# A change to a kernel

A Trainium2 kernel in Tile for eight cores. Each change is traced through the code before it is run; then its result is given, and at the end why.

## The inputs

From the reference program:

~~~python
kernel_name = 'mk_flamingo_gated_d1_seqx_r4_52eeda'
~~~

The reference program's inputs, by name, type and shape, before any split over the cores:

~~~text
x: bfloat16 [16, 256, 256]
ctx_768: bfloat16 [16, 256, 192]
g_xattn: bfloat16 [1]
g_ffn: bfloat16 [1]
L0_xattn_Wv: bfloat16 [128, 256]
L0_xattn_bv: bfloat16 [128]
L0_xattn_Wt: bfloat16 [128, 192]
L0_xattn_bt: bfloat16 [128]
L0_ffn_router_w: bfloat16 [256, 16]
L0_ffn_expert_bias: bfloat16 [16]
L0_ffn_shared_w1: bfloat16 [1, 256, 1024]
L0_ffn_shared_w2: bfloat16 [1, 256, 1024]
L0_ffn_shared_w3: bfloat16 [1, 1024, 256]
L0_ffn_routed_w1: bfloat16 [16, 256, 256]
L0_ffn_routed_w2: bfloat16 [16, 256, 256]
L0_ffn_routed_w3: bfloat16 [16, 256, 256]
~~~

## The kernel

This version passes the check below.

~~~python
from concourse import mybir
import concourse.bass as bass
import concourse.dve_ops as dve_ops
from concourse.kernels.custom_comms.operand import get_peer_info
from concourse.libnrt import PhysicalAddress, logical_to_physical_core_id
A = mybir.AluOpType
F = mybir.ActivationFunctionType
f32 = mybir.dt.float32
bf = mybir.dt.bfloat16
u32 = mybir.dt.uint32
i32 = mybir.dt.int32
f16 = mybir.dt.float16
ET = mybir.EngineType
B8 = ("core_a", "core_b", "hbm")
ROUND = 1.5 * 2.0 ** 34
def input_shard_spec():
    return {"x": (B8, None, None), "ctx_768": (B8, None, None)}
def kernel(tc, ins, outs):
    nc = tc.nc
    ins = {k: (v[:] if len(v.shape) == 1 else v[tuple([slice(None)] * len(v.shape))]) for k, v in ins.items()}
    from contextlib import ExitStack
    with ExitStack() as st:
        T, AC, V, G = nc.tensor, nc.scalar, nc.vector, nc.gpsimd
        W = st.enter_context(tc.sbuf_pool(name="w", bufs=1))
        S = st.enter_context(tc.sbuf_pool(name="s", bufs=1))
        R = st.enter_context(tc.sbuf_pool(name="r", bufs=3))
        GB = st.enter_context(tc.sbuf_pool(name="gb", bufs=2))
        Pall = W.tile([128, 16, 4, 512], bf, name="Pall")
        early = Pall[:, 11:16].rearrange("p e c t -> p (e c t)")
        used = [0]
        def front_tile(shape, dt):
            n = 1
            for d_ in shape[1:]:
                n *= d_
            n2 = n * (2 if dt == f32 else 1)
            ap = early[0:shape[0], used[0]:used[0] + n2]
            used[0] += n2
            if dt == f32:
                ap = ap.bitcast(f32)
            return ap.rearrange("p (a b) -> p a b", a=shape[1]) if len(shape) == 3 else ap
        pf_ctx = tc.psum_pool(name="pf", bufs=8)
        PF = pf_ctx.__enter__()
        creg = {et: tuple(eng.to_reg(i) for i in (1, 2, 512)) for et, eng in ((ET.PE, T), (ET.Activation, AC), (ET.DVE, V))}
        st.enter_context(tc.manual_schedule(engines={ET.PE, ET.Activation, ET.DVE, ET.Pool, ET.SP}))
        xb = S.tile([128, 4, 256], bf, name="xb")
        xv = ins["x"].rearrange("b s d -> (b s) d").rearrange("(c p) d -> p c d", p=128)
        cx = front_tile([128, 4, 192], bf)
        wt = S.tile([128, 192], bf, name="wt")
        wv = S.tile([128, 256], bf, name="wv")
        gg = S.tile([128, 2], bf, name="gg")
        bvt = S.tile([128, 2], bf, name="bvt")
        eb = S.tile([128, 16], bf, name="eb")
        wr = S.tile([128, 2, 16], bf, name="wr")
        nc.sync.dma_start(out=xb[:, 0:2, :], in_=xv[:, 0:2, :])
        nc.scalar.dma_start(out=cx[:].rearrange("p (b c) d -> p b (c d)", b=2), in_=ins["ctx_768"].rearrange("b (p c) d -> p b (c d)", c=2))
        nc.sync.dma_start(out=xb[:, 2:4, :], in_=xv[:, 2:4, :])
        nc.scalar.dma_start(out=wt[:], in_=ins["L0_xattn_Wt"])
        nc.sync.dma_start(out=bvt[:, 1:2], in_=ins["L0_xattn_bt"].unsqueeze(1))
        nc.scalar.dma_start(out=wv[:], in_=ins["L0_xattn_Wv"])
        nc.sync.dma_start(out=bvt[:, 0:1], in_=ins["L0_xattn_bv"].unsqueeze(1))
        nc.sync.dma_start(out=gg[:, 0:1], in_=ins["g_xattn"].unsqueeze(0).broadcast_to([128, 1]))
        nc.sync.dma_start(out=gg[:, 1:2], in_=ins["g_ffn"].unsqueeze(0).broadcast_to([128, 1]))
        onesb = S.tile([128, 128], bf, name="onesb")
        V.memset(onesb[:], 1.0)
        ident = S.tile([128, 128], bf, name="ident")
        G.affine_select(out=ident[:], in_=onesb[:], pattern=[[-1, 128]], compare_op=A.is_equal, fill=0.0, base=0, channel_multiplier=1)
        onesf = S.tile([128, 128], f32, name="onesf")
        V.memset(onesf[:], 1.0)
        zw = S.tile([128, 512], bf, name="zw")
        V.memset(zw[:], 0.0)
        nh = S.tile([128, 4], f32, name="nh")
        V.memset(nh[:], -0.5)
        dm = S.tile([128, 1], f32, name="dm")
        AC.activation(dm[:], nh[:, 0:1], F.Silu)
        G.dma_start(out=wr[:], in_=ins["L0_ffn_router_w"].rearrange("(k p) e -> p k e", p=128))
        G.dma_start(out=eb[:], in_=ins["L0_ffn_expert_bias"].unsqueeze(0).broadcast_to([128, 16]))
        sw1 = W.tile([128, 2, 1024], bf, name="sw1")
        sw2 = W.tile([128, 2, 1024], bf, name="sw2")
        sw3 = W.tile([128, 8, 256], bf, name="sw3")
        nc.sync.dma_start(out=sw1[:], in_=ins["L0_ffn_shared_w1"][0].rearrange("(k p) h -> p k h", p=128))
        nc.sync.dma_start(out=sw2[:], in_=ins["L0_ffn_shared_w2"][0].rearrange("(k p) h -> p k h", p=128))
        nc.sync.dma_start(out=sw3[:], in_=ins["L0_ffn_shared_w3"][0].rearrange("(k p) h -> p k h", p=128))
        rw = []
        for n in ("w1", "w2", "w3"):
            t = W.tile([128, 16 * 512], bf, name=f"r{n}")
            for g in range(4):
                nc.sync.dma_start(out=t[:, g * 2048:(g + 1) * 2048].rearrange("p (e k h) -> p e k h", e=4, k=2), in_=ins[f"L0_ffn_routed_{n}"][g * 4:(g + 1) * 4].rearrange("e (k p) h -> p e k h", p=128))
            rw.append(t)
        def pf():
            return PF.tile([128, 512], f32, name="pf", tag="pf")
        def pf16():
            return pf().bitcast(bf).rearrange("p (k t) -> p k t", k=2)
        def warm(n, w=512):
            p = pf()
            for _ in range(n):
                T.matmul(p[:, 0:w], onesb[:], zw[:, 0:w], start=True, stop=True)
        warm(4)
        ysb = [S.tile([128, 2, 512], bf, name=f"ysb{i}") for i in range(3)]
        wtT = S.tile([96, 2, 128], bf, name="wtT")
        wvT = S.tile([128, 2, 128], bf, name="wvT")
        cT = front_tile([96, 2, 512], bf)
        mv1 = S.tile([128, 4, 2], f32, name="mv1")
        st1 = S.tile([128, 4, 6], f32, name="st1")
        ve1 = S.tile([128, 4], f32, name="ve1")
        rs1 = S.tile([128, 4], f32, name="rs1")
        sum2 = S.tile([128, 4], f32, name="sum2")
        ssq2 = S.tile([128, 4], f32, name="ssq2")
        m2 = S.tile([128, 4], f32, name="m2")
        mm2 = S.tile([128, 4], f32, name="mm2")
        ve2 = S.tile([128, 4], f32, name="ve2")
        rs2 = S.tile([128, 4], f32, name="rs2")
        x1 = S.tile([128, 4, 256], f32, name="x1")
        xn = front_tile([128, 4, 256], bf)
        xT = front_tile([128, 2, 512], bf)
        vT = front_tile([128, 512], bf)
        v2 = front_tile([128, 512], bf)
        tT = front_tile([128, 512], bf)
        t2 = front_tile([128, 512], bf)
        hi = S.tile([128, 4, 256], bf, name="hi")
        lo = front_tile([128, 4, 256], bf)
        hT = S.tile([128, 2, 512], bf, name="hT")
        lT = front_tile([128, 2, 512], bf)
        nq = S.tile([128, 8], f32, name="nq")
        rtv = S.tile([128, 8], f32, name="rtv")
        si = S.tile([128, 4], f32, name="si")
        ga = S.tile([128, 4], f32, name="ga")
        tg = S.tile([128, 2], f32, name="tg")
        rth = S.tile([128, 2, 4], bf, name="rth")
        bvf = S.tile([128, 2], f32, name="bvf")
        dsb = front_tile([128, 4, 256], f32)
        xc = dsb
        junk = front_tile([128, 256], bf)
        def stats(b):
            h = slice(2 * b, 2 * b + 2)
            for c in (2 * b, 2 * b + 1):
                V.bn_stats(st1[:, c, :], xb[:, c, :])
            for c in (2 * b, 2 * b + 1):
                V.bn_aggr(mv1[:, c, :], st1[:, c, :])
            V.tensor_scalar(ve1[:, h], mv1[:, h, 1], 1e-5, None, A.add)
            G.tensor_tensor(rs1[:, h], ve1[:, h], nh[:, h], A.pow)
        def norms(i0, n, pn):
            h = slice(i0, i0 + n)
            V.tensor_scalar(nq[:, h], pn, 1e-37, None, A.max)
            G.tensor_tensor(rtv[:, h], nq[:, h], nh[:, 0:n], A.pow)
        def norm_x(b):
            for c in (2 * b, 2 * b + 1):
                V.tensor_scalar(xn[:, c, :], xb[:, c, :], mv1[:, c, 0:1], rs1[:, c:c + 1], A.subtract, A.mult)
        utri = S.tile([128, 128], bf, name="utri")
        kc = S.tile([1, 16], f32, name="kc")
        iote = S.tile([128, 4, 16], u32, name="iote")
        iot1 = S.tile([128, 512], f16, name="iot1")
        ebh = S.tile([128, 16], f32, name="ebh")
        iot8 = S.tile([128, 8, 8], f32, name="iot8")
        tok1 = S.tile([128, 2, 4], f32, name="tok1")
        stats(0)
        stats(1)
        G.memset(ysb[0][:], 0.0)
        pcs = {}
        def tcx(b):
            pcs[b] = pf16()
            for k in range(2):
                for i in range(2):
                    T.transpose(pcs[b][0:96, k, i * 128:(i + 1) * 128], cx[:, 2 * b + i, k * 96:(k + 1) * 96], ident[:])
        def cT_evac(b):
            bs = slice(b * 256, b * 256 + 256)
            AC.copy(cT[:, :, bs].rearrange("q k (p i) -> q k p i", i=2), pcs[b][0:96, :, 0:256].rearrange("q k (i p) -> q k p i", i=2))
        tcx(0)
        cT_evac(0)
        pw = pf().bitcast(bf)
        for k in range(2):
            T.transpose(pw[0:96, k * 128:(k + 1) * 128], wt[:, k * 96:(k + 1) * 96], ident[:])
        tcx(1)
        pw2 = pf().bitcast(bf)
        for k in range(2):
            T.transpose(pw2[:, k * 128:(k + 1) * 128], wv[:, k * 128:(k + 1) * 128], ident[:])
        norm_x(0)
        V.tensor_copy(bvf[:], bvt[:])
        AC.copy(wtT[:].rearrange("p k h -> p (k h)"), pw[0:96, 0:256])
        cT_evac(1)
        AC.copy(wvT[:].rearrange("p k h -> p (k h)"), pw2[:, 0:256])
        AC.activation(tg[:], gg[:], F.Tanh)
        def tmm(b):
            bs = slice(b * 256, b * 256 + 256)
            p = pf()[:, 0:256]
            for k in range(2):
                T.matmul(p, wtT[:, k, :], cT[:, k, bs], start=(k == 0), stop=(k == 1))
            AC.activation(t2[:, bs], p, F.Square, bias=bvf[:, 1:2])
            AC.activation(tT[:, bs], p, F.Identity, bias=bvf[:, 1:2])
        def norm(s_, b, i0):
            p = pf()[:, 0:2]
            for i in range(2):
                c = 2 * b + i
                T.matmul(p[:, i:i + 1], s_[:, c * 128:(c + 1) * 128], onesb[:, 0:1], start=True, stop=True)
            norms(i0, 2, p)
        def tnorm(b):
            norm(t2, b, 2 * b)
        def vnorm(b):
            norm(v2, b, 4 + 2 * b)
        prts = {}
        def rt_split(b):
            o = slice(2 * b, 2 * b + 2)
            V.tensor_copy(rth[:, 0, o], rtv[:, o])
            V.tensor_tensor(rth[:, 1, o], rtv[:, o], rth[:, 0, o], A.subtract)
            prts[b] = pf()[:, 0:256]
            for i_ in range(2):
                c = 2 * b + i_
                for i in range(2):
                    T.matmul(prts[b][:, i_ * 128:(i_ + 1) * 128], rth[:, i, c:c + 1].broadcast_to([128, 128]), ident[:], start=(i == 0), stop=(i == 1))
        pxs = {}
        def tx(b):
            pxs[b] = pf16()
            for i in range(2):
                for k in range(2):
                    T.transpose(pxs[b][:, k, i * 128:(i + 1) * 128], xn[:, 2 * b + i, k * 128:(k + 1) * 128], ident[:])
        pvs = {}
        def pv_(b):
            bs = slice(b * 256, b * 256 + 256)
            pvs[b] = pf()[:, 0:256]
            for k in range(2):
                T.matmul(pvs[b], wvT[:, k, :], xT[:, k, bs], start=(k == 0), stop=(k == 1))
            AC.activation(v2[:, bs], pvs[b], F.Square, bias=bvf[:, 0:1])
        def vT_evac(b):
            V.tensor_scalar(vT[:, b * 256:b * 256 + 256], pvs[b], bvf[:, 0:1], None, A.add)
        def dots(b):
            p = pf()
            for i in range(2):
                c = 2 * b + i
                T.matmul(p[:, i * 256:(i + 1) * 256], vT[:, c * 128:(c + 1) * 128], tT[:, b * 256:(b + 1) * 256], start=True, stop=True)
            AC.copy(dsb[:, 2 * b:2 * b + 2, :].rearrange("p c t -> p (c t)"), p[:])
        def xT_evac(b):
            V.tensor_copy(xT[:, :, b * 256:b * 256 + 256], pxs[b][:, :, 0:256])
        def scales(b):
            o = slice(2 * b, 2 * b + 2)
            h = slice(4 + 2 * b, 6 + 2 * b)
            V.scalar_tensor_tensor(si[:, o], nq[:, h], 1e8, rtv[:, h], A.mult, A.mult)
            V.tensor_scalar(ga[:, o], rtv[:, h], tg[:, 0:1], None, A.mult)
        def u_(c):
            b = c // 2
            V.scalar_tensor_tensor(dsb[:, c, :], prts[b], si[:, c:c + 1], dsb[:, c, :], A.min, A.mult)
        def x1_(c):
            V.scalar_tensor_tensor(x1[:, c, :], dsb[:, c, :], ga[:, c:c + 1], xb[:, c, :], A.mult, A.add, accum_out=sum2[:, c:c + 1])
            AC.activation(junk[:], x1[:, c, :], F.Square, accum_out=ssq2[:, c:c + 1])
        tx(0)
        tmm(0)
        xT_evac(0)
        norm_x(1)
        pv_(0)
        tx(1)
        tnorm(0)
        xT_evac(1)
        tmm(1)
        vT_evac(0)
        vnorm(0)
        tnorm(1)
        dots(0)
        rt_split(0)
        pv_(1)
        scales(0)
        u_(0)
        u_(1)
        vT_evac(1)
        vnorm(1)
        dots(1)
        rt_split(1)
        x1_(0)
        x1_(1)
        scales(1)
        G.affine_select(out=utri[:], in_=onesb[:], pattern=[[1, 128]], compare_op=A.is_ge, fill=0.0, base=0, channel_multiplier=-1)
        G.tensor_scalar(ebh[:], eb[:], 0.5, None, A.add)
        G.iota(iote[:], pattern=[[0, 4], [1, 16]], base=0, channel_multiplier=0)
        G.iota(kc[:], pattern=[[-2048, 16]], base=30720, channel_multiplier=0, allow_small_or_imprecise_dtypes=True)
        G.iota(iot1[:], pattern=[[1, 512]], base=1, channel_multiplier=0, allow_small_or_imprecise_dtypes=True)
        def lnstat(b):
            o = slice(2 * b, 2 * b + 2)
            V.scalar_tensor_tensor(mm2[:, o], sum2[:, o], -1.0 / 65536, sum2[:, o], A.mult, A.mult)
            V.tensor_scalar(m2[:, o], sum2[:, o], -1.0 / 256, None, A.mult)
            V.scalar_tensor_tensor(ve2[:, o], ssq2[:, o], 1.0 / 256, mm2[:, o], A.mult, A.add)
            V.tensor_scalar(ve2[:, o], ve2[:, o], 0.0, 1e-5, A.max, A.add)
            G.tensor_tensor(rs2[:, o], ve2[:, o], nh[:, o], A.pow)
            for c in (2 * b, 2 * b + 1):
                if b:
                    V.tensor_scalar(xc[:, c, :], x1[:, c, :], m2[:, c:c + 1], None, A.add)
                else:
                    AC.activation(xc[:, c, :], x1[:, c, :], F.Identity, bias=m2[:, c:c + 1])
        def hi_(c, eng):
            if eng is AC:
                AC.activation(hi[:, c, :], xc[:, c, :], F.Copy, scale=rs2[:, c:c + 1])
            else:
                V.tensor_scalar(hi[:, c, :], xc[:, c, :], rs2[:, c:c + 1], None, A.mult)
        def lo_(c, eng=V):
            if eng is V:
                V.scalar_tensor_tensor(lo[:, c, :], xc[:, c, :], rs2[:, c:c + 1], hi[:, c, :], A.mult, A.subtract)
            else:
                AC.activation(xc[:, c, :], xc[:, c, :], F.Copy, scale=rs2[:, c:c + 1])
                G.tensor_tensor(lo[:, c, :], xc[:, c, :], hi[:, c, :], A.subtract)
        def tr(s_, b):
            p = pf16()
            for i in range(2):
                for k in range(2):
                    T.transpose(p[:, k, i * 128:(i + 1) * 128], s_[:, 2 * b + i, k * 128:(k + 1) * 128], ident[:])
            return p
        def ev(eng, d, p, b):
            bs = slice(b * 256, b * 256 + 256)
            (eng.copy if eng is AC else eng.tensor_copy)(d[:, :, bs], p[:, :, 0:256])
        u_(2)
        u_(3)
        warm(10)
        lnstat(0)
        x1_(2)
        x1_(3)
        hi_(0, AC)
        hi_(1, V)
        ph0 = tr(hi, 0)
        lnstat(1)
        lo_(0, G)
        lo_(1, G)
        for t in ysb[1:]:
            G.memset(t[:], 0.0)
        ev(V, hT, ph0, 0)
        sh, sp = {}, {}
        def up_half(m, b):
            bs = slice(b * 256, b * 256 + 256)
            if m not in sp:
                sp[m] = (pf(), pf())
            for p, w in zip(sp[m], (sw1, sw2)):
                for k in range(2):
                    T.matmul(p[:, bs], w[:, k, m * 128:(m + 1) * 128], hT[:, k, bs], start=(k == 0), stop=(k == 1), skip_group_check=True)
        def glu(m, p1, p2):
            s = R.tile([128, 512], bf, name="s")
            AC.activation(s[:], p1, F.Silu)
            h = GB.tile([128, 512], bf, name=f"h{m}", bufs=1)
            c2 = R.tile([128, 512], bf, name="c2")
            AC.copy(c2[:], p2)
            G.tensor_tensor(h[:], s[:], c2[:], A.mult)
            sh[m] = h
        up_half(0, 0)
        hi_(2, AC)
        hi_(3, V)
        ph1 = tr(hi, 1)
        lo_(2)
        lo_(3)
        ev(V, hT, ph1, 1)
        def router(i, s_):
            for c in range(4):
                for k in range(2):
                    T.matmul(plog[:, c * 16:(c + 1) * 16], s_[:, k, c * 128:(c + 1) * 128], wr[:, k, :], start=(i == 0 and c == 0 and k == 0), stop=(i == 1 and k == 1), skip_group_check=True)
        plog = pf()[:, 0:64]
        pls = [tr(lo, 0)]
        up_half(1, 0)
        router(0, hT)
        pls.append(tr(lo, 1))
        ev(AC, lT, pls[0], 0)
        ev(V, lT, pls[1], 1)
        up_half(0, 1)
        th = S.tile([128, 4, 16], f32, name="th")
        router(1, lT)
        AC.activation(th[:].rearrange("p c e -> p (c e)"), plog, F.Tanh, scale=0.5)
        up_half(1, 1)
        glu(0, sp[0][0], sp[0][1])
        glu(1, sp[1][0], sp[1][1])
        G.iota(iot8[:], pattern=[[0, 8], [128, 8]], base=0, channel_multiplier=0, allow_small_or_imprecise_dtypes=True)
        G.iota(tok1[:], pattern=[[0, 2], [128, 4]], base=1, channel_multiplier=1, allow_small_or_imprecise_dtypes=True)
        for b in range(2):
            up_half(2, b)
        glu(2, *sp[2])
        up_half(3, 0)
        ss = S.tile([128, 4, 16], f32, name="ss")
        V.scalar_tensor_tensor(ss[:], th[:], 0.5, ebh[:].unsqueeze(1).broadcast_to([128, 4, 16]), A.mult, A.add)
        mx = S.tile([128, 4, 8], f32, name="mx")
        ix = S.tile([128, 4, 8], u32, name="ix")
        for c in range(4):
            V.max(mx[:, c, :], ss[:, c, :])
        for c in range(4):
            V.max_index(ix[:, c, :], mx[:, c, :], ss[:, c, :])
        ek = S.tile([128, 2, 4, 16], bf, name="ek")
        for k in range(2):
            V.tensor_tensor(ek[:, k], iote[:], ix[:, :, k:k + 1].broadcast_to([128, 4, 16]), A.is_equal)
        mk = S.tile([128, 4, 16], bf, name="mk")
        V.tensor_tensor(mk[:], ek[:, 0], ek[:, 1], A.add)
        mkf = mk[:].rearrange("p c e -> p (c e)")
        prk = pf()
        T.matmul(prk[:, 0:64], utri[:], mkf, start=True, stop=False, skip_group_check=True)
        for c in range(3):
            n = 3 - c
            T.matmul(prk[:, (c + 1) * 16:64].rearrange("p (n e) -> p n e", n=n), onesb[:], mk[:, c:c + 1, :].broadcast_to([128, n, 16]), start=False, stop=False, skip_group_check=True)
        for c in range(4):
            T.matmul(prk[:, 64:80], onesb[:], mk[:, c, :], start=False, stop=(c == 3), skip_group_check=True)
        key = S.tile([1, 2, 16], f32, name="key")
        mx8 = S.tile([1, 2, 8], f32, name="mx8")
        nn = S.tile([1, 2, 16], i32, name="nn")
        ne = S.tile([1, 2, 16], i32, name="ne")
        ef = S.tile([1, 2, 8], f32, name="ef")
        def slots(g):
            V.max(mx8[:, g, :], key[:, g, :])
            V.tensor_scalar(ef[:, g, :], mx8[:, g, :], ROUND, ROUND, A.add, A.subtract)
            V.tensor_tensor(nn[:, g, 0:8], mx8[:, g, :], ef[:, g, :], A.subtract)
            V.tensor_scalar(nn[:, g, 8:16], nn[:, g, 0:8], 256.0, None, A.min)
        def indices(g):
            V.tensor_scalar(ne[:, g, 0:8], ef[:, g, :], -1.0 / 2048, 15.0, A.mult, A.add)
            V.tensor_scalar(ne[:, g, 8:16], ef[:, g, :], -0.25, 7680.0, A.mult, A.add)
        V.scalar_tensor_tensor(key[:, 1, :], prk[0:1, 64:80], 1.0, kc[:], A.min, A.mult)
        V.scalar_tensor_tensor(key[:, 0, :], prk[0:1, 64:80], 1.0, key[:, 1, :], A.max, A.add)
        slots(0)
        indices(0)
        rk1 = S.tile([128, 4, 16], f32, name="rk1")
        V.tensor_tensor(rk1[:], prk[:, 0:64].rearrange("p (c e) -> p c e", c=4), mk[:], A.mult)
        def load(t, et, lo_, hi_):
            return nc.values_load_multi_w_load_instructions(t, engines=[et], min_val=lo_, max_val=hi_, skip_runtime_bounds_check_because="the counts are clamped and sum to two per token")[1]
        ex, ew = {}, {}
        def shapes(et, eng, g=0):
            one, two, half = creg[et]
            v = load(nn[0:1, g, 0:8 if et == ET.Activation else 16], et, 1, 512)
            for j in range(0, 8, 4):
                eng.move_shape([eng.shape_register(j + i) for i in range(4)], [[(one, v[j + i]), (one, one), (one, one), (one, one)] for i in range(4)])
                if et != ET.Activation:
                    eng.move_shape([eng.shape_register(16 + j + i) for i in range(4)], [[(one, v[8 + j + i]), (one, one), (one, one), (one, one)] for i in range(4)])
                if j == 0:
                    yield
            if et == ET.Activation:
                for j in range(0, 8, 4):
                    eng.move_shape([eng.shape_register(16 + j + i) for i in range(4)], [[(one, v[j + i]), (half, two), (one, one), (one, one)] for i in range(4)])
            yield
        def n1(eng, ap, e):
            return ap.shape_from_register(eng.shape_register(e % 8 if e < 16 else 16 + e % 8))
        def nd(eng, ap, e):
            return ap.shape_from_register(eng.shape_register(16 + e % 8))
        def select(e):
            for c in range(4):
                r = e if c > 1 else 16 + e
                V.tensor_scalar(n1(V, Pall[:, e, c, :], r), n1(V, iot1[:], r), rk1[:].rearrange("p c e -> p (c e)")[:, bass.ds(ex[e] + c * 16, 1)], None, A.is_equal)
        list(shapes(ET.DVE, V))
        ex.update(enumerate(load(ne[0:1, 0, 0:8], ET.DVE, 0, 15)))
        select(0)
        select(1)
        nf = S.tile([128, 16], f32, name="nf")
        V.tensor_copy(nf[:], prk[:, 64:80])
        inc = S.tile([128, 16], f32, name="inc")
        V.tensor_tensor_scan(inc[:], onesf[:, 0:16], nf[:], 0.0, A.mult, A.add)
        off = S.tile([128, 16], f32, name="off")
        V.tensor_tensor(off[:], inc[:], nf[:], A.subtract)
        inc8 = S.tile([1, 2, 8], f32, name="inc8")
        offi = S.tile([1, 2, 8], i32, name="offi")
        alli = S.tile([1, 1], i32, name="alli")
        def offsets(g):
            V.tensor_tensor_scan(inc8[:, g, :], onesf[0:1, 0:8], nn[:, g, 0:8], inc8[:, 0, 7:8] if g else 0.0, A.mult, A.add)
            V.tensor_tensor(offi[:, g, :], inc8[:, g, :], nn[:, g, 0:8], A.subtract)
        offsets(0)
        V.tensor_copy(alli[:], inc8[:, 0, 7:8])
        sc = S.tile([128, 4, 16], f32, name="sc")
        G.tensor_scalar(sc[:], th[:], 0.5, 0.5, A.mult, A.add)
        q = S.tile([128, 4, 16], f32, name="q")
        V.tensor_tensor(q[:], rk1[:], off[:].unsqueeze(1).broadcast_to([128, 4, 16]), A.add)
        pq = S.tile([128, 2, 2, 4, 16], f32, name="pq")
        for i, z in enumerate((q, sc)):
            for k in range(2):
                V.tensor_tensor(pq[:, i, k], ek[:, k], z[:], A.mult)
        pg = S.tile([128, 2, 8], f32, name="pg")
        V.tensor_reduce(pg[:].rearrange("p a (k c) -> p a k c", k=2), pq[:], mybir.AxisListType.X, A.add)
        select(2)
        pi = S.tile([128, 8], i32, name="pi")
        V.tensor_scalar(pi[:], pg[:, 0, :], -1.0, None, A.add)
        ri = S.tile([128, 8], i32, name="ri")
        V.tensor_scalar(ri[:], pi[:], 127, None, A.bitwise_and)
        rf = S.tile([128, 8], f32, name="rf")
        V.tensor_scalar(rf[:], ri[:], 1.0, None, A.add)
        tf = S.tile([128, 8], f32, name="tf")
        V.tensor_tensor(tf[:], pg[:, 0, :], rf[:], A.subtract)
        At = S.tile([128, 8, 8], f16, name="At")
        V.tensor_tensor(At[:], iot8[:], tf[:].unsqueeze(2).broadcast_to([128, 8, 8]), A.is_equal)
        select(3)
        select(4)
        Am = S.tile([128, 8, 2, 8], f16, name="Am")
        Bm = S.tile([128, 8, 128], f16, name="Bm")
        def meta_a():
            G.tensor_tensor(Am[:, :, 0, :], At[:], tok1[:].rearrange("p k c -> p (k c)").unsqueeze(2).broadcast_to([128, 8, 8]), A.mult)
            G.tensor_tensor(Am[:, :, 1, :], At[:], pg[:, 1, :].unsqueeze(2).broadcast_to([128, 8, 8]), A.mult)
        def meta_b(*js):
            for i in js:
                G.tensor_scalar(Bm[:, i, :], iot1[:, 0:128], rf[:, i:i + 1], None, A.is_equal)
        ycomp = W.tile([128, 2, 1568], bf, name="ycomp")
        Gj = Pall[:, 2:4].rearrange("p a c t -> p (a c) t")
        yj = Pall[:, 0].rearrange("p c (h t) -> p (c h) t", h=2)
        me = S.tile([128, 2, 8], f32, name="me")
        xgs, hs = {}, {}
        def gather(e):
            p = pu()
            for k in range(2):
                for c in (3, 2, 1, 0):
                    r = e if c > 1 else 16 + e
                    T.matmul(n1(T, p[:, k, :], r), hi[:, c, k * 128:(k + 1) * 128], n1(T, Pall[:, e, c, :], r), start=(c == 3), stop=(c == 0), skip_group_check=True)
            xg = Pall[:, e, 0:2, :]
            AC.activation(nd(AC, xg, e), nd(AC, p[:], e), F.Copy)
            xgs[e] = xg
        def up(e, w):
            p = pu()
            for m in range(2):
                for k in range(2):
                    T.matmul(n1(T, p[:, m, :], e), w[:, bass.ds(ew[e] + (k * 256 + m * 128), 128)], n1(T, xgs[e][:, k, :], e), start=(k == 0), stop=(k == 1))
            return p
        def hidden_silu(e):
            p = up(e, rw[0])
            s = GB.tile([128, 2, 512], bf, name="sg")
            AC.activation(nd(AC, s[:], e), nd(AC, p[:], e), F.Silu)
            return s
        def hidden_mul(e, s):
            p = up(e, rw[1])
            h = GB.tile([128, 2, 512], bf, name="hg")
            for m in range(2):
                V.custom_op(dve_ops.TENSOR_TENSOR_REDUCE, out=n1(V, h[:, m, :], e), in0=n1(V, p[:, m, :], e), in1=n1(V, s[:, m, :], e), s1=1.0)
            hs[e] = h
        def down(e):
            h = hs.pop(e)
            p = pu()
            for d in range(2):
                for m in range(2):
                    T.matmul(n1(T, p[:, d, :], e), rw[2][:, bass.ds(ew[e] + (m * 256 + d * 128), 128)], n1(T, h[:, m, :], e), start=(m == 0), stop=(m == 1))
            y = ysb[e % 3]
            AC.activation(nd(AC, y[:], e), nd(AC, p[:], e), F.Copy)
            return y
        def place(e, y):
            V.tensor_copy(ycomp[:, :, bass.ds(offs[e], 512)] if e else ycomp[:, :, 0:512], y[:])
        outs_todo = list(range(8))
        def out_mm():
            shared_out(outs_todo.pop(0))
        up_half(3, 1)
        glu(3, *sp[3])
        pf_ctx.__exit__(None, None, None)
        PU = st.enter_context(tc.psum_pool(name="pu", bufs=4, reuse_waits="tile"))
        def pu():
            return PU.tile([128, 2, 512], f32, name="pu", tag="pu")
        accu = pu()
        acc = [accu[:, i, :].rearrange("p (c d) -> p c d", c=2) for i in range(2)]
        def shared(m):
            p = pu()
            for i, w in enumerate((sw1, sw2)):
                for k in range(2):
                    T.matmul(p[:, i, :], w[:, k, m * 128:(m + 1) * 128], hT[:, k, :], start=(k == 0), stop=(k == 1))
            glu(m, p[:, 0, :], p[:, 1, :])
        def shared_out(m):
            for c in range(3):
                T.matmul(acc[c // 2][:, c % 2, :], sh[m][:, c * 128:(c + 1) * 128], sw3[:, m, :], start=(m == 0 and c % 2 == 0), stop=(m == 7), skip_group_check=True)
        def shared_last(*ms):
            for m in ms:
                T.matmul(o3, sh[m][:, 384:512], sw3[:, m, :], start=(m == 0), stop=False, skip_group_check=True)
        list(shapes(ET.Activation, AC))
        shared(4)
        list(shapes(ET.PE, T))
        gather(0)
        shared(5)
        out_mm()
        out_mm()
        gather(1)
        ew.update(enumerate(load(ne[0:1, 0, 8:16], ET.PE, 0, 7680)))
        offs = list(load(offi[0:1, 0, :], ET.DVE, 0, 1031))
        todo = list(range(5, 8))
        for e in range(8):
            s = hidden_silu(e)
            if e:
                y = down(e - 1)
            hidden_mul(e, s)
            if e == 7:
                o3 = pu()[:, 0, 0:256]
                shared_last(0, 1)
            if e < 2:
                shared(6 + e)
                if not e:
                    meta_a()
                    meta_b(*range(8))
            if e == 2:
                pmu = pu()
                for i in range(8):
                    T.matmul(pmu[:, 0, 0:16], Bm[:, i, :], Am[:, i].rearrange("p a t -> p (a t)"), start=(i == 0), stop=(i == 7))
                V.tensor_copy(me[:].rearrange("p a t -> p (a t)"), pmu[:, 0, 0:16])
                for j in range(4):
                    G.tensor_scalar(Gj[:, j, :], iot1[:], me[:, 0, j:j + 1], me[:, 1, j:j + 1], A.is_equal, A.mult)
            if e < 3:
                out_mm()
                out_mm()
            for f_ in todo[:6]:
                select(f_)
            del todo[:6]
            if e:
                place(e - 1, y)
            if e + 2 < 8:
                gather(e + 2)
            if e == 2:
                for cs in (slice(0, 2), slice(2, 3)):
                    V.scalar_tensor_tensor(x1[:, cs, :], acc[cs.start // 2][:, 0:cs.stop - cs.start, :], tg[:, 1:2], x1[:, cs, :], A.mult, A.add)
            if 3 <= e < 7:
                j = e + 1
                V.tensor_scalar(Gj[:, j, :], iot1[:], me[:, 0, j:j + 1], me[:, 1, j:j + 1], A.is_equal, A.mult)
        y = down(7)
        shared_last(2, 3, 4, 5, 6, 7)
        place(7, y)
        mine = Pall[:, 1, 0:2, :].rearrange("p c (h t) -> p (c h) t", h=2)
        def yt(b):
            p = pu()[:, 0, :].bitcast(bf)
            for i in range(2):
                for d in range(2):
                    j = 2 * b + i
                    T.transpose(p[:, i * 256 + d * 128:i * 256 + d * 128 + 128], ycomp[:, d, j * 128:(j + 1) * 128], ident[:])
            dst = yj[:, 2 * b:2 * b + 2, :].rearrange("p j d -> p (j d)")
            if b % 2:
                V.tensor_copy(dst, p[:, 0:512])
            else:
                AC.copy(dst, p[:, 0:512])
        def part(o, c, b):
            for j in (2 * b, 2 * b + 1):
                T.matmul(o, Gj[:, j, c * 128:(c + 1) * 128], yj[:, j, :], start=(j == 0 and c < 3), stop=(j == 7), skip_group_check=True)
        for b in range(4):
            yt(b)
        for c in range(4):
            o = pu()[:, 0, 0:256] if c < 3 else o3
            for b in range(4):
                part(o, c, b)
            V.scalar_tensor_tensor(mine[:, c, :], o, tg[:, 1:2], x1[:, c, :], A.mult, A.add)
        every = W.tile([128, 4, 8, 256], bf, name="every")
        ov = outs[0].rearrange("b s d -> (b s) d").rearrange("(r c p) d -> c p r d", r=8, p=128)
        with tc.collective(replica_groups=[list(range(8))], shared_outs=[every[:]], sems=4) as cc:
            for arm in tc.SwitchCoreId([ET.Pool, ET.SP, ET.Activation], n=256):
                r = arm.logical % 8
                chip = [PhysicalAddress.from_phys(int(logical_to_physical_core_id(arm.logical - r + i, arm.node_id_4)), node_id=arm.node_id_4) for i in range(8)]
                root = chip[0]
                peers = [get_peer_info(p, root) for p in chip]
                if r:
                    for c in range(4):
                        cc.remote_dma(every[:, c, r, :], mine[:, c, :], remote_sem=cc.sems[c], pid=root.pnc, routing_id=root.rid, dma_engine_mask=peers[r].peer_dma_mask)
                else:
                    cc.wait_entry_barrier(synchronizes=[every[:]])
                    total = sum(bin(p.peer_dma_mask).count("1") for p in peers[1:])
                    for c in range(4):
                        nc.scalar.dma_start(out=ov[c][:, 0], in_=mine[:, c, :])
                    for c in range(4):
                        cc.wait_inc(cc.sems[c], total, acquire=[every[:, c]])
                        nc.sync.dma_start(out=ov[c][:, 1:8], in_=every[:, c, 1:8])
~~~

## The check

Each version is built for the chip and then run in the instruction-level simulator with its race detector on. The run must end, and the outputs must be finite and agree with the reference within bounds. A version can fail by a data race, a semaphore race, a deadlock, NaN or inf, wrong values, a read of memory that it has not written, or a refusal by the build. The simulator fills memory that was never written with NaN and refuses most reads of bytes that still belong to an earlier tile. Tile gives a tile its slot at its first write; tiles of one tag take their slots in the order in which the code first writes them, while other ready work may be reordered; a deadlock over slots is found when the kernel is built.

## Change 1, to the kernel above

~~~diff
--- before.py
+++ after.py
@@ -526,7 +526,11 @@
         glu(3, *sp[3])
         pf_ctx.__exit__(None, None, None)
         PU = st.enter_context(tc.psum_pool(name="pu", bufs=4, reuse_waits="tile"))
+        three = []
         def pu():
+            if three:
+                three.append(three.pop(0))
+                return three[-1]
             return PU.tile([128, 2, 512], f32, name="pu", tag="pu")
         accu = pu()
         acc = [accu[:, i, :].rearrange("p (c d) -> p c d", c=2) for i in range(2)]
@@ -592,6 +596,24 @@
         y = down(7)
         shared_last(2, 3, 4, 5, 6, 7)
         place(7, y)
+        more = nc.values_load(alli[0:1, 0:1], engines=[ET.PE, ET.Activation, ET.DVE], min_val=0, max_val=1032, skip_runtime_bounds_check_because="the counts are clamped and sum to two per token")
+        with tc.If(more < 1024):
+            V.match_replace(out=key[:, 1, :], in_to_replace=mx8[:, 0, :], in_values=key[:, 0, :], imm_value=0.0)
+            slots(1)
+            indices(1)
+            offsets(1)
+            for et, eng in ((ET.PE, T), (ET.Activation, AC), (ET.DVE, V)):
+                list(shapes(et, eng, 1))
+            ex.update((8 + i, v) for i, v in enumerate(load(ne[0:1, 1, 0:8], ET.DVE, 0, 15)))
+            ew.update((8 + i, v) for i, v in enumerate(load(ne[0:1, 1, 8:16], ET.PE, 0, 7680)))
+            offs += load(offi[0:1, 1, :], ET.DVE, 0, 1032)
+            three += [pu() for _ in range(3)]
+            for e in range(8, 16):
+                select(e)
+                gather(e)
+                hidden_mul(e, hidden_silu(e))
+                place(e, down(e))
+            three.clear()
         mine = Pall[:, 1, 0:2, :].rearrange("p c (h t) -> p (c h) t", h=2)
         def yt(b):
             p = pu()[:, 0, :].bitcast(bf)
~~~

### Trace

1. The diff in order.
 - Hunk 1: a list `three`; `pu()` hands out its entries in turn when it is not empty, else allocates tag `pu` (4 slots of 2 banks).
 - Hunk 2, line `more`: the i32 `alli` is read into PE, ACT and DVE, range 0 to 1032.
 - Hunk 2, `tc.If(more < 1024)`: `key[:, 1]`, `mx8`, `ef`, `nn`, `ne`, `inc8` and `offi` for group 1; shape registers 0..7 and 16..23 on three engines; `ex`, `ew` and `offs` for 8..15.
 - Hunk 2, loop: three PSUM tiles, `Pall[:, 8:16]`, tags `sg` and `hg`, `ysb`, `ycomp`.

2. What does `alli` hold? `V.tensor_copy(alli[:], inc8[:, 0, 7:8])` follows `offsets(0)`, so it is the sum of the eight counts of group 0. `key[:, 0]` is max(count, 1) plus 2048·(15−e) for an active expert, and 1 for an idle one. The max picks the lowest-indexed active experts. With 512 tokens and two experts each the true sum is 1024. Eight or fewer active experts give 1024 to 1031 (one real and seven placeholders at the extreme cannot occur with two per token, so the bound is safe). More than eight give less than 1024. The bound 1032 is legal and the condition means exactly "some active expert is left". `alli` is written before the read, under that name.

3. Can slot choice for group 1 go wrong? `match_replace` takes `mx8[:, 0]` and `key[:, 0]` and writes `key[:, 1]`, all f32 on partition 0 in SBUF. On the taken path the eight replaced keys are distinct active ones, so exactly eight entries become 0.0 and eight remain at 1 or above. `slots(1)` then finds counts of at least 1. ROUND is 1.5·2^34, where the fp32 spacing is 2048, so `ef` is the multiple and `nn` the count: key 8192+70 gives ef 8192, nn 70, index −4+15 = 11, weight offset −2048+7680 = 5632 = 11·512. An idle key of 1 gives ef 0, index 15, offset 7680, in range. Closed by the rounding in `slots`.

4. Do offsets match the positions of `q`? `off` is an exclusive scan over all 16 true counts in expert order. `offsets(1)` starts its scan at `inc8[:, 0, 7:8]`, the group 0 total. Active experts come first in descending key, that is ascending index, so both agree. Placeholders come after all real tokens, at 1024 or above; one that repeats expert 15 only writes there. The largest start is 1031, and 1031+512 = 1543 fits in 1568 columns. `place` copies 512 columns, so stale tails are overwritten by the next expert, and columns of 1024 and above are never transposed by `yt`.

5. Shape registers. `n1(.., 16+e)` for e = 8 gives argument 24, register 16+0; e = 15 gives 31, register 23. `n1(.., e)` gives e%8 = 0..7, also for e = 8, since it is below 16. These are the registers that `shapes(et, eng, 1)` rewrote from `nn[0:1, 1]`. On ACT registers 16..23 are the (count, 2) form that `nd` needs. No use of the group 0 shapes follows on those engines. Closed.

6. Does `select` trample live data? It writes `Pall[:, 8..15]`. `Gj` is `Pall[:, 2:4]`, `yj` is `Pall[:, 0]`, `mine` is `Pall[:, 1]`: disjoint. `early` is `Pall[:, 11:16]`, holding `xn`, `xT`, `dsb`, `lo`, `lT` and others, last read in the router phase. `x1`, `hi`, `rk1`, `iot1` and `prk`-derived tiles are in pool S or already evacuated. `gather` reads the same count columns that `select` wrote: ranks in chunks 0 and 1 never exceed 256, so the clamped width loses nothing. `xg` then overwrites chunks 0 and 1 after the matmuls read them, a WAR on the same tile that the tracked access history orders.

7. Is there a deadlock over `pu`? The right side of `three += [pu() for _ in range(3)]` is evaluated while `three` is empty, so three fresh tiles come from the pool. Live then: `o3` from e = 7, held until `part(o3, 3, b)`. `accu` had its last read at e = 2, and the tile of `down(7)` is read by the ACT copy before the If. So 1 + 3 = 4 slots. Inside, e = 8 uses t0 gather, t1 silu, t2 mul, t0 down; e = 9 starts at t1; e = 15 uses four more uses in rotation. Each reuse waits on a reader earlier in program order: down's t0 waits on the ACT copy into `xg`. No cycle. After `three.clear()` the `yt` tiles allocate from the pool, with the three free.

8. Are PSUM contents safe? Each tile has its own two banks, and the Trainium skill's page "PSUM — Partial Sum Buffer" says `first_mm` clears bits only in the bank it touches. The open sum in `o3` therefore survives the `start=True` matmuls of the block, and its later `start=False` parts add. In `gather`, c = 3 starts with full width and the narrower ones add. Each k or m half has its own bank.

9. Are the engines of the branch those that hold `more`? The body calls `V.*`, `T.matmul`, `AC.activation`, register loads and shape moves on PE, ACT and DVE. `glu`, `meta_a` and `meta_b`, which use Pool, are not called. `creg` holds constants for those three. No GpSimd operand touches PSUM. `custom_op` has one PSUM input and one SBUF input, within the one-PSUM-input rule.

10. `sg` and `hg` have two slots. e = 8 takes one of each, freed by the DVE and PE reads in order; `ysb[8%3]` is index 2, last read by `place(5)`. Then 0, 1 and so on, with `place` between. `ysb` was memset, so 512-column copies read written bytes. The names `ex`, `ew` and `offs` gain keys 8..15 before the loop; `offs` is a list, so `+=` extends it.

11. When the branch is skipped, nothing in it is needed later: `yt` reads `ycomp`, written by places 0..7, and `key[:, 1]` has no later reader. Values equal those of the version without the block. When it is taken, it completes the sum as steps 3 to 6 show.

12. Forecast: no fault was found. The riskiest new access is the triple of rotating PSUM tiles beside the open `o3`, closed by the count 1 + 3 = 4 and by separate banks. What remains is how the builder takes the branch over three of five engines and its register load, which the printed lines do not contradict.

Verdict before the run: it passes the check (chance of passing: 80 in 100).

### Result

The version passed the check.

## Why change 1 passed

A near version deadlocked:

~~~text
concourse.bass_interp.DeadlockException: Deadlock detected!
Tile pu_1287 (needed by I-1127, BassTileConditionalBlock from kernel.py::596) is waiting for a slot of tag 'pu' (without tag= or offset=, a tile's tag is its name) of pool 'pu' (bufs=4); only 1 of that tag's slots is held (by pu_1105), but this control-flow block can't start until as many are free as its body uses.
If the tiles on a line above must be live at the same time, raise bufs= for their tag or give some of them another tag.
Core 0, ins I-1572, InstMatmult from kernel.py::617 deadlocked waiting for instruction I-1570, InstTensorCopy from kernel.py::521 to complete in instruction I-1572
[cut]
~~~

From that version to this one:

~~~diff
--- before.py
+++ after.py
@@ -527,5 +527,9 @@
         pf_ctx.__exit__(None, None, None)
         PU = st.enter_context(tc.psum_pool(name="pu", bufs=4, reuse_waits="tile"))
+        three = []
         def pu():
+            if three:
+                three.append(three.pop(0))
+                return three[-1]
             return PU.tile([128, 2, 512], f32, name="pu", tag="pu")
         accu = pu()
@@ -604,4 +608,5 @@
             ew.update((8 + i, v) for i, v in enumerate(load(ne[0:1, 1, 8:16], ET.PE, 0, 7680)))
             offs += load(offi[0:1, 1, :], ET.DVE, 0, 1032)
+            three += [pu() for _ in range(3)]
             for e in range(8, 16):
                 select(e)
@@ -609,4 +614,5 @@
                 hidden_mul(e, hidden_silu(e))
                 place(e, down(e))
+            three.clear()
         mine = Pall[:, 1, 0:2, :].rearrange("p c (h t) -> p (c h) t", h=2)
         def yt(b):
~~~

The tight place is PSUM tag `pu`, which has `bufs=4`. Before the new block, `o3 = pu()[:, 0, 0:256]` opens a sum that `part` finishes only after the block, so one slot stays held across it.

The near version's message states the rule: a control-flow block "can't start until as many are free as its body uses". There, every `pu()` in the body allocated a fresh tile. The message finds only one slot held, by `pu_1105` (likely the `o3` tile). Three are therefore free and the block still cannot start, so the body must have been counted as using more than three, likely four.

Here `three += [pu() for _ in range(3)]` runs while `three` is empty and allocates exactly three tiles. After that, `three.append(three.pop(0))` hands the same three round: e = 8 takes t0, t1, t2, t0. The block needs 3 slots and `o3` holds 1, making 4. Reuse of a tile is then a dependency between instructions and needs no new slot. Each reuse waits for an earlier ACT or DVE read.

`three.clear()` returns the later `yt` and output calls to the pool. The sum in `o3` keeps its own banks. By the Trainium skill's page "PSUM — Partial Sum Buffer", a `first_mm` in another bank leaves its bits alone.

On a chip. No chip run of this version is shown, and a pass in the simulator leaves that open.

The trace in hindsight. The forecast was right. Step 7 decided it with 1 + 3 = 4. It counted live tiles and did not state the block-entry rule, which only the near version's message gives.

Step 2 is false in "1024 to 1031". Two distinct experts per token leave at most six placeholders, so the top is 1030. Step 4 is false in "The largest start is 1031". Nine active experts leave seven placeholders in group 1, whose last start is 1030, so the copy ends at 1542, inside 1568.

The pass settles the doubt in step 12 about building the branch over three engines. Whether the test's counts enter the branch is not shown.

To carry over. When a conditional block that allocates PSUM tiles is added, count the slots held across it plus the slots its body uses against `bufs`. For tag `pu` here, whose tiles in the body are all allocated there, the near version's message requires as many slots to be free as the body uses before the block starts.
